# A change to a kernel

A Trainium2 kernel in raw Bass. Each change is traced through the code before it is run; then its result is given, and at the end why.

## The inputs

From the reference program:

~~~python
kernel_name = 'mk_perceiver_d1_seqx_r2_924c67'
~~~

The reference program's inputs, by name, type and shape:

~~~text
x: float32 [16, 128, 512]
ctx_1024: float32 [16, 2048, 512]
L0_xattn_wq: float32 [512, 512]
L0_xattn_bq: float32 [512]
L0_xattn_wk: float32 [512, 512]
L0_xattn_bk: float32 [512]
L0_xattn_wv: float32 [512, 512]
L0_xattn_bv: float32 [512]
L0_xattn_wo: float32 [512, 512]
L0_xattn_bo: float32 [512]
L0_attn_ln1_scale: float32 [512]
L0_attn_ln1_bias: float32 [512]
L0_attn_wq: float32 [512, 16, 32]
L0_attn_wk: float32 [512, 16, 32]
L0_attn_wv: float32 [512, 16, 32]
L0_attn_wo: float32 [16, 32, 512]
L0_attn_ln2_scale: float32 [512]
L0_attn_ln2_bias: float32 [512]
L0_attn_w1: float32 [512, 2048]
L0_attn_b1: float32 [2048]
L0_attn_w2: float32 [2048, 512]
L0_attn_b2: float32 [512]
L0_ffn_w_gate: float32 [1408, 512]
L0_ffn_w_up: float32 [1408, 512]
L0_ffn_w_down: float32 [512, 1408]
~~~

## The kernel

This version passes the check below. Parts that the changes do not touch are left out, as marked.

~~~python
import numpy as np
import concourse.bass as bass
from concourse import mybir
from contextlib import ExitStack
F32 = mybir.dt.float32
F32R = mybir.dt.float32r
ACT = mybir.ActivationFunctionType
ALU = mybir.AluOpType
AX = mybir.AxisListType
P = 128
B, S, D = 16, 128, 512
KEYS = 2048
NH, DH = 16, 32
DC = D // P
HG = P // DH
# ... lines 16 to 20 left out
START = 1
# ... lines 22 to 60 left out
    return nc.Fori(start, end, engines=[eng.engine], hint_back_edge=True)
# ... lines 62 to 66 left out
def norm_stats(dve, src, st, eps, chain, before, var_ready):
# ... lines 68 to 73 left out
    dve.tensor_scalar(st[:, 8:9], st[:, 6:7], 0.5, None, ALU.mult).then_inc(chain, 1)
    dve.tensor_scalar(st[:, 7:8], st[:, 7:8], 1.0 / D, eps, ALU.mult, ALU.add).then_inc(chain, 1)
    dve.tensor_scalar(st[:, 10:11], st[:, 10:11], st[:, 10:11], 0.25, ALU.mult, ALU.mult).then_inc(chain, 1)
# ... lines 77 to 80 left out
def q_stage(nc, sc, bank, x, wq, bq, q_all, id_t, raw):
# ... lines 82 to 101 left out
    stored = [sc.sem(f"q_stored{k}") for k in range(2)]
# ... lines 103 to 111 left out
    def store(sp, m):
        for g in range(DC):
            sp.wait_ge(q_ready, START + m * DC + (g + 1))
            sp.dma_start(q_v[m][g], q_out[:, g % 2]).then_inc(stored[g % 2], 16)
    def await_stored(eng, m):
        for k in range(2):
            eng.wait_ge(stored[k], START + 32 * (m + 1))
# ... lines 119 to 129 left out
    def weights_hi(act):
        act.wait_ge(w_loaded, START + 16)
        for c in range(DC):
            act.activation(w[0][:, c], raw[:, c], ACT.Copy).then_inc(w_hi, 1)
# ... lines 134 to 136 left out
    def turned_hi(act, m):
        for j in range(MT):
            act.wait_ge(turned, START + m * MT + (j + 1))
            act.activation(yT[0][:, :, j * S:(j + 1) * S], tr[:, j].rearrange("p (c s) -> p c s", c=DC),
                           ACT.Copy).then_inc(yT_hi, 1)
    def scaled_out(act, m):
        for g in range(DC):
            act.wait_ge(projected, START + m * DC + (g + 1))
            if m or g >= 2:
                act.wait_ge(stored[g % 2], START + m * 32 + 16 * (g // 2))
            act.activation(q_out[:, g % 2].rearrange("p j s -> p (j s)"), pr[:, g % 2], ACT.Identity,
                           bias=bs_t[:, g:g + 1], scale=scale).then_inc(q_ready, 1)
    def normalise(dve, m):
# ... lines 150 to 155 left out
        for j in range(MT):
            dve.wait_ge(rstd_ready, START + (MT + m if m else j + 1))
            dve.tensor_scalar(y_t[:, j], x_t[:, j], st[:, j, 8:9], rstd[:, j:j + 1],
                              ALU.subtract, ALU.mult).then_inc(y_ready, 1)
# ... lines 160 to 163 left out
    def turned_lo(dve, m):
        for j in range(MT):
            dve.wait_ge(yT_hi, START + m * MT + (j + 1))
            hi = yT[0][:, :, j * S:(j + 1) * S]
            dve.tensor_tensor(yT[1][:, :, j * S:(j + 1) * S], tr[:, j].rearrange("p (c s) -> p c s", c=DC),
                              hi.bitcast(F32), ALU.subtract).then_inc(yT_ready, 1)
# ... lines 170 to 187 left out
    q.load_x, q.load_weights, q.store, q.await_stored = load_x, load_weights, store, await_stored
    q.w_loaded, q.w_ready, q.w_hi, q.b_loaded, q.bias_ready = w_loaded, w_ready, w_hi, b_loaded, bias_ready
    q.x_loaded, q.chain, q.var_ready, q.rstd_ready, q.y_ready = x_loaded, chain, var_ready, rstd_ready, y_ready
    q.turned, q.yT_hi, q.projected, q.q_ready, q.stored = turned, yT_hi, projected, q_ready, stored
# ... lines 192 to 194 left out
    q.normalise, q.weights_lo, q.turned_lo = normalise, weights_lo, turned_lo
    q.turn, q.project, q.await_out, q.yT_ready = turn, project, await_out, yT_ready
    return q
def await_count(eng, sem, value):
    if not isinstance(value, int) or value > 0:
# ... lines 200 to 202 left out
class Tile:
    def __init__(self, n, k):
        self.n, self.k = n, k
    def back(self, d):
        return Tile(self.n + (self.k - d) // UNROLL, (self.k - d) % UNROLL)
    def count(self, per=1, plus=0):
        return self.n * (UNROLL * per) + (self.k * per + plus)
    def ring(self, n):
        return self.k % n
    def exists(self):
        return not isinstance(self.n, int) or 0 <= self.n < B // UNROLL
def pipeline(nc, eng, step, depth, first=0):
    for k in range(first, UNROLL):
        step(Tile(0, k))
    with looped(nc, eng, 1, B // UNROLL) as n:
        for k in range(UNROLL):
# ... lines 219 to 224 stand in the diff
    stage = Stage()
    eps_k = 0.001
    weights = (wo, *w_qkv, wo2)
    w_t = [[sc.at(f"s_w{n}_{k}", [P, DC, D], F32R, kb + 8 * k) for k in range(2)]
           for n, kb in enumerate((107, 123, 155, 171, 33))]
    w_raw = sc.at("s_w_raw", [P, 2, DC, D], F32, 139)
    rows = {name: sc.at(f"s_{name}", [P, D], F32, kb)
            for name, kb in (("bo", 199), ("s1", 201), ("b1", 203), ("s2", 97), ("b2", 99))}
    causal = sc.at("s_causal", [P, S], F32, 205)
    half = sc.at("s_half", [P, 1], F32, 205.5)
# ... lines 235 to 256 left out
    bank = [banks[:, k] for k in (0, 7, 6, 2, 3, 4, 5, 1)]
# ... lines 258 to 263 left out
    x1_ready, u_ready, xu_ready = sc.sem("s_x1_ready"), sc.sem("s_u_ready"), sc.sem("s_xu_ready")
# ... lines 265 to 278 left out
    def load_weights(sp, n):
        await_count(sp, w_ready, n - 1)
        sp.dma_start(w_raw[:, n % 2], weights[n]).then_inc(wload[n % 2], 16)
    def load_first_rows(sp):
        for name, src in (("bo", bo), ("s1", ln1[0]), ("b1", ln1[1])):
            sp.dma_start(rows[name][:], src.to_broadcast([P, D])).then_inc(rows_loaded, 16)
    def load_last_rows(sp):
        for name, src in (("s2", ln2[0]), ("b2", ln2[1])):
            sp.dma_start(rows[name][:], src.to_broadcast([P, D])).then_inc(rows_loaded, 16)
    def load_tile(sp, s):
        await_count(sp, attT_lo, s.count(plus=-1))
# ... lines 290 to 297 stand in the diff
                stage.after.load_first(sp)
            elif drain(s) is not None:
                stage.after.load_weights(sp, drain(s) + 1)
            e = s.back(4)
            if e.exists():
                sp.wait_ge(r_ready, START + e.count(plus=1))
                sp.dma_start(resid_v[e.n][e.k], r_out[:, e.ring(2)]).then_inc(r_stored[e.ring(2)], 16)
                sp.wait_ge(z_ready, START + e.count(plus=1))
                sp.dma_start(y2_v[e.n][e.k], z_out[:, e.ring(2)]).then_inc(z_stored[e.ring(2)], 16)
        pipeline(nc, sp, step, 4, first=2)
    def constants(pool):
# ... lines 309 to 316 left out
    def pool_step(pool, s):
        if s.exists():
            pool.wait_ge(x_loaded[s.ring(2)], START + s.back(s.ring(2)).count(8, 16))
            await_count(pool, x1_ready, s.count(plus=-1))
# ... lines 321 to 324 left out
            rsqrt(pool, 1, s)
            pool.wait_ge(yn_ready, START + s.count(plus=1))
            pool.tensor_tensor(ys[:], yn[:], rows["s1"][:], ALU.mult).then_inc(ys_ready, 1)
            pool.wait_ge(ys_ready, START + s.count(plus=1))
            await_count(pool, t2, s.count(plus=-1))
            pool.tensor_tensor(y[:, s.ring(2)], ys[:], rows["b1"][:], ALU.add).then_inc(y_ready, 1)
        e = s.back(3)
        if e.exists():
            rsqrt(pool, 2, e)
            pool.wait_ge(zn_ready, START + e.count(plus=1))
            pool.tensor_tensor(zs[:], zn[:], rows["s2"][:], ALU.mult).then_inc(zs_ready, 1)
# ... lines 336 to 343 stand in the diff
        pipeline(nc, pool, step, 3, first=1)
    def weights_hi(act, n):
        act.wait_ge(wload[n % 2], START + 16 * (n // 2 + 1))
        act.activation(w_t[n][0][:], w_raw[:, n % 2], ACT.Copy).then_inc(w_hi, 1)
    def input_hi(act, s):
        act.wait_ge(att_loaded[s.ring(2)], START + s.back(s.ring(2)).count(8, 16))
        await_count(act, m1, s.count())
        act.activation(attT[0][:], att_t[:, s.ring(2)], ACT.Copy).then_inc(attT_hi, 1)
    def act_step(act, s):
        e = s.back(1)
        if e.exists():
            act.wait_ge(t2, START + e.count(plus=1))
            act.activation(yT[0][:], bank[1], ACT.Copy).then_inc(yT_hi, 1)
        e = s.back(3)
        if e.exists():
            act.wait_ge(an_ready, START + e.count(plus=1))
            await_count(act, m3, e.count())
            act.activation(anT[0][:], an[:], ACT.Copy).then_inc(anT_hi, 1)
        e = s.back(1)
        if e.exists():
# ... lines 364 to 367 left out
            act.activation(v_t[:, e.ring(2)], bank[7], ACT.Copy).then_inc(v_ready, 1)
            act.wait_ge(t3, START + e.count(2, 1))
            act.activation(qT[:], bank[5], ACT.Copy).then_inc(qT_ready, 1)
    def scalar(act):
# ... lines 372 to 386 left out
        act_step(act, Tile(0, 1))
# ... lines 388 to 391 left out
    def normalise(dve, k, dst, src, s, done):
        dve.wait_ge(rstd_ready[k], START + s.count(plus=1))
        dve.tensor_scalar(dst, src, st[:, k, 8:9], rstd[:, k:k + 1], ALU.subtract, ALU.mult).then_inc(done, 1)
# ... lines 395 to 397 left out
    def mask_products(dve, e, n):
# ... lines 399 to 401 left out
        dve.tensor_tensor(am[:, j], bank[3 + j].rearrange("p (g s) -> p g s", g=DC), mask,
                          ALU.mult).then_inc(am_ready, 1)
# ... lines 404 to 406 left out
    def input_norm(dve, s):
# ... lines 408 to 410 left out
        dve.tensor_tensor(x1[:], bank[2], xbo[:, s.ring(2)], ALU.add).then_inc(x1_ready, 1)
        dve.wait_ge(x1_ready, START + s.count(plus=1))
        stats(dve, 0, x1[:], s)
        normalise(dve, 0, u[:, s.k], x1[:], s, u_ready)
        dve.wait_ge(u_ready, START + s.count(plus=1))
        stats(dve, 1, u[:, s.k], s)
        await_count(dve, ys_ready, s.count())
        normalise(dve, 1, yn[:], u[:, s.k], s, yn_ready)
    def turned_lo(dve, e):
        dve.wait_ge(yT_hi, START + e.count(plus=1))
# ... lines 421 to 427 stand in the diff
            dve.wait_ge(nd, START + e.count(plus=1))
            dve.reciprocal(rden[:], bank[4]).then_inc(rden_ready, 1)
            dve.wait_ge(rden_ready, START + e.count(plus=1))
            await_count(dve, anT_lo, e.count())
            dve.tensor_tensor(an[:], bank[3], rden[:], ALU.mult).then_inc(an_ready, 1)
        if drain(s) == 1:
            for j in range(3):
                stage.after.input_lo(dve, 0, j, stage.after.first_tr[j])
        if drain(s) == 2:
            stage.after.hidden_lo(dve, 0, 0)
# ... lines 438 to 462 left out
            dve.wait_ge(m3, START + e.count(plus=1))
            dve.tensor_tensor(xm[:], bank[2], u[:, e.k], ALU.add).then_inc(xm_ready, 1)
            dve.wait_ge(xu_ready, START + e.count(plus=1))
            await_count(dve, r_stored[e.ring(2)], e.back(e.ring(2)).count(8))
            dve.tensor_tensor(r_out[:, e.ring(2)], bank[2], xu[:, e.k], ALU.add).then_inc(r_ready, 1)
            dve.wait_ge(xm_ready, START + e.count(plus=1))
            stats(dve, 2, xm[:], e)
            await_count(dve, zs_ready, e.count())
            normalise(dve, 2, zn[:], xm[:], e, zn_ready)
        e = s.back(1)
# ... lines 473 to 480 stand in the diff
        dve_step(dve, Tile(0, 1))
        weights_lo(dve, 4)
        pipeline(nc, dve, step, 3, first=2)
    def transposes(pe, dst, src, done):
        for c in range(DC):
            mm = pe.transpose(dst[:, c * P:(c + 1) * P], src[:, c * P:(c + 1) * P], id_t[:])
        mm.then_inc(done, 1)
    def query_keys(pe, e, first):
        for g in range(DC):
            cols = slice(g * P, (g + 1) * P)
# ... lines 491 to 495 left out
    def product(pe, dst, lhs, n, e, done):
        w = w_t[n]
        if isinstance(e.n, int) and e.n == 0 and e.k == 0:
# ... lines 499 to 503 left out
    def input_product(pe, s):
        pe.wait_ge(attT_lo, START + s.count(plus=1))
        await_count(pe, r_ready, s.back(3).count())
        product(pe, bank[2], attT, 0, s, m1)
    def turn_input(pe, e):
        pe.wait_ge(y_ready, START + e.count(plus=1))
        await_count(pe, k_ready, e.count())
        transposes(pe, bank[1], y[:, e.ring(2)], t2)
    def queries(pe, e):
        pe.wait_ge(yT_lo, START + e.count(plus=1))
        await_count(pe, q_ready, e.count())
        product(pe, bank[0], yT, 1, e, qkv)
    def keys_values(pe, e):
        product(pe, bank[1], yT, 2, e, qkv)
        await_count(pe, v_ready, e.count())
        product(pe, bank[7], yT, 3, e, qkv)
    def turn_features(pe, e):
        pe.wait_ge(q_ready, START + e.count(plus=1))
        await_count(pe, am_ready, e.count(HG))
# ... lines 523 to 528 stand in the diff
            if e.exists():
                turn_input(pe, e)
            e = s.back(2)
            if e.exists():
                pe.wait_ge(qT_ready, START + e.count(plus=1))
                pe.wait_ge(kT_ready, START + e.count(plus=1))
                query_keys(pe, e, 0)
            if drain(s) == 1:
                pe.wait_ge(v_ready, START + B)
                for j in range(3):
                    stage.after.turn(pe, 0, j, stage.after.first_tr[j])
            if s.exists():
                input_product(pe, s)
            e = s.back(1)
            if e.exists():
                queries(pe, e)
# ... lines 545 to 552 left out
            if e.exists():
                pe.wait_ge(anT_hi, START + e.count(plus=1))
                pe.wait_ge(anT_lo, START + e.count(plus=1))
                pe.wait_ge(x1_ready, START + (s.count(plus=1) if s.exists() else B))
# ... lines 557 to 560 left out
            if e.exists():
                keys_values(pe, e)
# ... lines 563 to 568 left out
                        mm = pe.matmul(bank[3][j * DH:(j + 1) * DH, g * P:(g + 1) * P],
                                       v_t[:, e.ring(2), g * P + j * DH:g * P + (j + 1) * DH], am[:, j, g],
                                       start=True, stop=True)
                for j in range(HG):
                    mm = pe.matmul(bank[4][j * DH:(j + 1) * DH, :], ones[:],
                                   am[:, j].rearrange("p g s -> p (g s)"), start=True, stop=True)
                mm.then_inc(nd, 1)
            if drain(s) == 1:
                pe.wait_ge(stage.after.yT_lo, START + MT)
                stage.after.hidden(pe, 0, 0, first=True)
                stage.after.hidden(pe, 0, 1, first=True)
# ... lines 580 to 590 stand in the diff
        load_weights, load_first_rows, load_last_rows, load_tile)
# ... lines 592 to 598 stand in the diff
    stage.qkv, stage.r_ready, stage.xm_ready = qkv, r_ready, xm_ready
    stage.r_stored, stage.z_stored = r_stored, z_stored
    return stage
def attention_phase(nc, x, wq, bq, ctx, wk, bk, wv, bv, ident, wo, bo, ln1, w_qkv, wo2, ln2,
                    q_all, attT, resid, y2, w1, b1, w2, b2, w_ff, x2, wq_ff, out):
    NS = NKC * DC
    ADDS = NS - DC
    LAST = B - 1
    ITEM_BANKS = ((), (5,), (5, 0), (5, 6, 0))
    LAST_BANKS = (5, 6, 0)
# ... lines 609 to 620 left out
    with ExitStack() as stack:
# ... lines 622 to 627 left out
        total = sc.at("x_total", [P, DC, HG, S], F32, 85)
# ... lines 629 to 634 left out
        recip = sc.at("x_recip", [P, D], F32, 101)
# ... lines 636 to 649 left out
        bank = sc.ps("bank", [P, 8, KC])
# ... lines 651 to 658 left out
        m_done, maxed, negated, shift_cols = (
            sc.sem("x_m_done"), sc.sem("x_maxed"), sc.sem("x_negated"), sc.sem("x_shift_cols"))
        turned, shift_ready = sc.sem("x_turned"), sc.sem("x_shift_ready")
        scored, exped, pv_done = sc.sem("x_scored"), sc.sem("x_exped"), sc.sem("x_pv_done")
        paired, summed, added, den_done = sc.sem("x_paired"), sc.sem("x_summed"), sc.sem("x_added"), sc.sem("x_den_done")
        recip_ready, normed, out_ready, stored = (
            sc.sem("x_recip_ready"), sc.sem("x_normed"), sc.sem("x_out_ready"), sc.sem("x_stored"))
        gathered, den_out = sc.sem("x_gathered"), sc.sem("x_den_out")
        q = q_stage(nc, sc, bank, x, wq, bq, q_all, id_t, raw[2])
        late = self_stage(nc, sc, bank, attT, x, wo, bo, ln1, w_qkv, wo2, ln2, resid, y2, id_t, ones)
# ... lines 669 to 674 stand in the diff
            return slice(n * m, (n + 1) * m)
        def add_pairs(eng, i, s):
            eng.wait_ge(exped, START + i * NS + (s + 1))
            eng.wait_ge(summed, START + i * NS + s)
            eng.tensor_tensor(pairs[:], probsT[:, s % 2, :, 0:2], probsT[:, s % 2, :, 2:4], ALU.add).then_inc(paired, 1)
        def add_up(eng, i, s):
            add_pairs(eng, i, s)
            eng.wait_ge(paired, START + i * NS + (s + 1))
            if s < DC:
                eng.wait_ge(den_done, START + i)
                eng.tensor_tensor(total[:, s], pairs[:, :, 0], pairs[:, :, 1], ALU.add).then_inc(summed, 1)
            else:
# ... lines 687 to 689 left out
                eng.tensor_tensor(total[:, s % DC], total[:, s % DC], part[:], ALU.add).then_inc(added, 1)
        block = sc.block(fresh=True)
        @block.sync
        def _(sp):
            def load_ctx(n, c):
                await_count(sp, ctx_ready, n * NKC + c)
                sp.dma_start(ctx_raw[:], ctx[n][c]).then_inc(ctx_loaded, 16)
            def load_q_max(n):
                await_count(sp, m_done, n * NS)
                sp.dma_start(q_max[:], q_all[n].rearrange("g p s -> p g s")).then_inc(q_max_loaded, 16)
            def load_q(i):
                await_count(sp, scored, i * NS)
                sp.dma_start(q_t[:], q_all[i].rearrange("g p s -> p g s")).then_inc(q_loaded, 16)
# ... lines 703 to 708 stand in the diff
                load_ctx(i + 1, 2)
                load_ctx(i + 1, 3)
                if ahead:
                    load_ctx(i + 2, 0)
                load_q(i + 1)
                store(i)
            q.load_x(sp, 0)
            sp.dma_start(id_t[:], ident).then_inc(id_loaded, 16)
            q.load_weights(sp)
            load_ctx(0, 0)
            q.load_x(sp, 1)
            for m in range(B // MT):
                q.store(sp, m)
# ... lines 722 to 730 left out
            q.await_stored(sp, B // MT - 1)
            with looped(nc, sp, 0, B - 2) as i:
                macro(i)
            macro(B - 2, ahead=False)
            sp.wait_ge(v_done, START + B * KT)
            sp.wait_ge(stored, START + 16 * LAST)
            late.load_weights(sp, 0)
            late.load_tile(sp, FIRST)
            late.load_first_rows(sp)
            late.load_weights(sp, 1)
# ... lines 741 to 751 stand in the diff
        def _(pool):
            def split_ctx(n, c):
                pool.wait_ge(ctx_loaded, START + (n * NKC + c + 1) * 16)
                await_count(pool, v_done, n * KT + (c - 1) * TPC)
                pool.tensor_tensor(ctx_t[0][:, c % 2], ctx_raw[:], one[:].to_broadcast([P, DC, KC]),
                                   ALU.mult).then_inc(ctx_hi, 1)
                pool.wait_ge(ctx_hi, START + n * NKC + (c + 1))
                pool.tensor_tensor(ctx_t[1][:, c % 2], ctx_raw[:], ctx_t[0][:, c % 2].bitcast(F32),
                                   ALU.subtract).then_inc(ctx_ready, 1)
            def add_bias(i):
                pool.wait_ge(normed, START + (i + 1))
                pool.wait_ge(stored, START + i * 16)
                pool.tensor_tensor(out_t[:].rearrange("p (g s) -> p g s", g=DC),
                                   recip[:].rearrange("p (g s) -> p g s", g=DC),
                                   bv_t[:].rearrange("p (g o) -> p g o", o=1).to_broadcast([P, DC, S]),
                                   ALU.add).then_inc(out_ready, 1)
            def normalise(i):
                pool.wait_ge(recip_ready, START + (i + 1))
                pool.wait_ge(gathered, START + (i + 1) * NS)
                pool.tensor_tensor(recip[:], acc_t[:].rearrange("p g s -> p (g s)"), recip[:],
                                   ALU.mult).then_inc(normed, 1)
            def macro(i, ahead=True):
# ... lines 774 to 780 left out
                add_bias(i)
# ... lines 782 to 785 left out
            late.constants(pool)
            pool.wait_ge(set_up, START + 3)
            for c in range(NKC):
                q.inverse_root(pool, c)
                if c == 0:
                    pool.wait_ge(q.w_ready, START + DC)
                split_ctx(0, c)
            split_ctx(1, 0)
            pool.wait_ge(loaded, START + 32)
            q.await_stored(pool, B // MT - 1)
            with looped(nc, pool, 0, B - 2) as i:
                macro(i)
            macro(B - 2, ahead=False)
# ... lines 799 to 807 stand in the diff
        def _(act):
            def item(n, kind, c, t, b):
                if kind == "k":
                    act.wait_ge(k_done, START + n * NS + (c * DC + t + 1))
                    act.activation(k_t[:, t, cols(c, KC)], bank[:, b], ACT.Identity,
                                   bias=bk_t[:, t:t + 1]).then_inc(k_ready, 1)
                else:
                    act.wait_ge(v_done, START + n * KT + (c * TPC + t + 1))
                    act.activation(v_t[:, c * TPC + t, :], bank[:, b], ACT.Copy).then_inc(v_ready, 1)
            def exp(i, s):
                act.wait_ge(scored, START + i * NS + (s + 1))
                act.wait_ge(pv_done, START + i * NS + max(s - 1, 0))
# ... lines 820 to 822 left out
            def copy_shift(n):
                act.wait_ge(turned, START + (n + 1))
                act.activation(shift[:], bank[:, 6, 0:S], ACT.Copy).then_inc(shift_ready, 1)
            def copy_den(i):
                act.wait_ge(den_done, START + (i + 1))
                act.wait_ge(recip_ready, START + i)
                act.activation(den_t[:], bank[:, 1], ACT.Copy).then_inc(den_out, 1)
# ... lines 830 to 846 left out
            for n, (sem, w) in enumerate(((wk_loaded, wk_t), (wv_loaded, wv_t))):
                act.wait_ge(sem, START + 16)
                act.activation(w[0][:], raw[n][:], ACT.Copy).then_inc(w_hi, 1)
# ... lines 850 to 859 left out
                    q.turned_hi(act, c + 1)
            with looped(nc, act, 0, LAST) as i:
                macro(i)
            copy_shift(LAST)
            item(LAST, "v", NKC - 1, TPC - 1, 5)
            for s in range(NS):
                exp(LAST, s)
                if s in (3, 5, 7, 9):
                    late.weights_hi(act, (s - 3) // 2)
                if s == 5:
# ... lines 870 to 876 stand in the diff
        @block.vector
        def _(dve):
            def maximum(n, m):
                c, g = divmod(m, DC)
                dve.wait_ge(m_done, START + n * NS + (m + 1))
                dve.tensor_reduce(maxima[:, c, cols(g, HG)], scores, AX.X, ALU.max).then_inc(maxed, HG)
            def maximum_by_head(n, m, banks):
                c, g = divmod(m, DC)
                dve.wait_ge(m_done, START + n * NS + (m + 1))
                for j in range(HG):
                    dve.tensor_reduce(maxima[:, c, g * HG + j:g * HG + j + 1], banks[:, j], AX.X,
                                      ALU.max).then_inc(maxed, 1)
            def gather(i, s):
                g = s % DC
                dve.wait_ge(pv_done, START + i * NS + (s + 1))
                if s == 0:
                    dve.wait_ge(normed, START + i)
# ... lines 894 to 902 left out
                dve.wait_ge(negated, START + (n + 1))
                await_count(dve, turned, n)
                by_row = neg_max[:].rearrange("p (g j) -> p j g", g=DC)
                slots = shift_in[:].rearrange("p (j r) -> p j r", r=DH)
                dve.tensor_copy(slots[:, :, 0:2 * DC:2].bitcast(F32R), by_row).then_inc(shift_cols, 1)
                dve.wait_ge(shift_cols, START + 2 * n + 1)
                dve.tensor_tensor(slots[:, :, 1:2 * DC:2], by_row, slots[:, :, 0:2 * DC:2],
                                  ALU.subtract).then_inc(shift_cols, 1)
            def invert(i):
                dve.wait_ge(den_out, START + (i + 1))
# ... lines 913 to 923 stand in the diff
                        maximum_by_head(i + 1, s - DC, tops)
                    if s:
                        gather(i, s - 1)
                maximum_by_head(i + 1, NS - 4, tops)
                maximum_by_head(i + 1, NS - 3, scores)
                gather(i, NS - 1)
                maximum_by_head(i + 1, NS - 2, scores)
                maximum_by_head(i + 1, NS - 1, tops)
                negate(i + 1)
                invert(i)
            q.normalise(dve, 0)
            q.weights_lo(dve)
            q.turned_lo(dve, 0)
# ... lines 937 to 946 left out
            for c in range(NKC):
# ... lines 948 to 951 left out
                if c < NKC - 1:
                    q.turned_lo(dve, c + 1)
            negate(0)
            with looped(nc, dve, 0, LAST) as i:
                macro(i)
            for s in range(NS):
                if s == NS - 1:
                    late.input_norm(dve, FIRST)
                add_pairs(dve, LAST, s)
                if s in (3, 5, 7, 9):
                    late.weights_lo(dve, (s - 3) // 2)
                if s == 6:
# ... lines 964 to 972 stand in the diff
        def _(pe):
            def item(n, kind, c, t, b):
                if kind == "k":
                    if t == 0:
                        pe.wait_ge(ctx_ready, START + n * NKC + (c + 1))
                    for d in range(DC):
                        mm = split_matmul(pe, bank[:, b], [w[:, d, cols(t, P)] for w in wk_t],
                                          [x[:, c % 2, d] for x in ctx_t], d == 0, d == DC - 1)
                    mm.then_inc(k_done, 1)
                else:
# ... lines 983 to 1003 left out
            def score(i, s):
# ... lines 1005 to 1016 left out
                mm.then_inc(scored, 1)
            def weigh(i, s, last=False):
# ... lines 1019 to 1029 left out
                mm.then_inc(pv_done, 1)
            def denominators(i, b):
                pe.wait_ge(added, START + (i + 1) * ADDS)
                for j in range(HG):
                    mm = pe.matmul(bank[rows(j), b].rearrange("p (g s) -> p g s", g=DC), ones[:], total[:, :, j],
                                   start=True, stop=True)
                mm.then_inc(den_done, 1)
            def sum_up(s):
                if s == 0:
                    await_item(LAST, "v", NKC - 1, TPC - 1)
                pe.wait_ge(paired, START + LAST * NS + (s + 1))
# ... lines 1041 to 1044 left out
                mm.then_inc(summed if s < NS - 1 else den_done, 1)
# ... lines 1046 to 1049 left out
            def macro(i):
# ... lines 1051 to 1053 left out
                for s in range(NS):
# ... lines 1055 to 1065 left out
                    else:
                        pe.wait_ge(den_out, START + i)
# ... lines 1068 to 1140 left out
            with looped(nc, pe, 0, LAST) as i:
                macro(i)
            await_maxed(LAST, NS - 1, 2)
            item(LAST, "v", NKC - 1, TPC - 1, 5)
            pe.wait_ge(den_out, START + LAST)
            for s in range(NS):
                if s:
                    pe.wait_ge(exped, START + LAST * NS + s)
                score(LAST, s)
                if s:
                    weigh(LAST, s - 1, last=True)
                    sum_up(s - 1)
                if s == 8:
# ... lines 1154 to 1159 stand in the diff
HID = 2048
FT = HID // P
FF = 1408
BLOCK = 16
WCOLS = 3 * FF * D // P
QW = 384
QPIECES = WCOLS // QW
QPER = 14
QLINKS = 8
def in_blocks(a):
# ... lines 1170 to 1172 left out
def block_scales(dve, src, sc4, width, chain, before):
# ... lines 1174 to 1177 left out
    dve.tensor_scalar(scl, amax, 1.0 / 6.0, 1e-12, ALU.mult, ALU.max).then_inc(chain, 1)
    dve.wait_ge(chain, before + 2)
    dve.reciprocal(rec, scl).then_inc(chain, 1)
    dve.wait_ge(chain, before + 3)
    dve.tensor_scalar(rec_less, rec, 1.0 - 2.0 ** -23, None, ALU.mult).then_inc(chain, 1)
def to_grid(dve, z, mag, chain, before, done):
# ... lines 1184 to 1188 left out
    dve.scalar_tensor_tensor(out=z, in0=mag, scalar=1.5 * 2.0 ** 22, in1=z, op0=ALU.mult,
                             op1=ALU.add).then_inc(chain, 1)
    dve.wait_ge(chain, before + 3)
    dve.scalar_tensor_tensor(out=z, in0=mag, scalar=-1.5 * 2.0 ** 22, in1=z, op0=ALU.mult,
                             op1=ALU.add).then_inc(done, 1)
def quantise(dve, dst, src, mag, sc4, width, chain, before, rounded, rounded_before):
# ... lines 1195 to 1197 left out
    dve.tensor_tensor(in_blocks(dst), in_blocks(src), spread(sc4[3], nb), ALU.mult).then_inc(chain, 1)
# ... lines 1199 to 1201 left out
    return dve.tensor_tensor(in_blocks(dst), in_blocks(dst), spread(sc4[1], nb), ALU.mult)
FC = FF // P
CHUNKS = ((0, 512), (512, 512), (1024, 384))
def mlp_stage(nc, sc, banks, before, y2, w1, b1, w2, b2, w_ff, resid, x2, wq_ff, id_t):
# ... lines 1206 to 1226 left out
    acc_done, out_ready, stored = sc.sem("m_acc_done"), sc.sem("m_out_ready"), sc.sem("m_stored")
    NM = B // MT
    y_v, r_v, x2_v = (a.rearrange("(m j) s d -> m s j d", j=MT) for a in (y2, resid, x2))
    ff_loaded, ff_stored = [[sc.sem(f"m_ff_{n}{k}") for k in range(2)] for n in ("loaded", "stored")]
# ... lines 1231 to 1237 left out
    stage = Stage()
    AHEAD = 3
    def ff_pieces(m):
        return QPER * m - QPER // 2 if not isinstance(m, int) or m > 0 else 0
    def ff_stores(m, k):
        if isinstance(m, int):
# ... lines 1244 to 1255 left out
    def load_ff(sp, m, n, first=False, last=False):
        await_count(sp, ff_ready, ff_pieces(m) + max(n - 1, 0))
        sp.dma_start(ff_src[:, n % 2], ff_at(ff_v, m, n, first, last)).then_inc(ff_loaded[n % 2], 16)
    def store_ff(sp, m, n, first=False, last=False):
# ... lines 1260 to 1272 left out
        load_ff(sp, 0, 0, first=True)
        load_ff(sp, 0, 1, first=True)
    def sync(sp):
        def macro(m, first=False, last=False):
            if last:
                stage.after.sync_first(sp)
            if not first:
                sp.wait_ge(out_ready, START + m * MT)
                sp.dma_start(r_t[:], r_v[m]).then_inc(r_loaded, 16)
                sp.dma_start(x2_v[m - 1], out_t[:]).then_inc(stored, 16)
# ... lines 1283 to 1322 left out
        sp.dma_start(x2_v[NM - 1], out_t[:]).then_inc(stored, 16)
# ... lines 1324 to 1327 left out
    def gpsimd(pool):
        def add_bias(m, columns):
            pool.wait_ge(r_loaded, START + m * 16 + 16)
            pool.wait_ge(gelu_done, START + m * FT + columns)
            for j in range(MT):
                pool.tensor_tensor(r_t[:, j], r_t[:, j], b2_t[:], ALU.add).then_inc(rb_ready, 1)
        for f in range(AHEAD, FT):
            weights_lo(pool, f)
        pool.wait_ge(loaded, START + 32)
        with looped(nc, pool, 0, NM - 1) as m:
            add_bias(m, FT - 1)
        add_bias(NM - 1, FT - 5)
    def weights_hi(act, f):
# ... lines 1341 to 1347 left out
        for raw, w in weight_halves(f):
            act.activation(w[0][:], raw, ACT.Copy).then_inc(w_hi, 1)
    def input_hi(act, m, j, src):
        act.wait_ge(turned, START + m * MT + (j + 1))
        act.activation(yT[0][:, :, j * S:(j + 1) * S], src.rearrange("p (c s) -> p c s", c=DC),
                       ACT.Copy).then_inc(yT_hi, 1)
    def gelu(act, m, f):
# ... lines 1355 to 1358 left out
        act.activation(hT[0][:, f % 2], hf[:, f % 2], ACT.Copy).then_inc(h_hi, 1)
# ... lines 1360 to 1389 left out
    def vector(dve):
        def macro(m, first=False, last=False):
            for f in range(FT):
                if not first or f >= 2:
                    hidden_lo(dve, m, f)
                if first and LATE <= f < LATE + FIRST_FF:
                    quantise_piece(dve, m, f - LATE)
                if not first and not last and f < QPER:
                    quantise_piece(dve, m, f)
                if last and f in LAST_COLUMNS:
                    quantise_piece(dve, m, LAST_COLUMNS.index(f))
                if last:
                    stage.after.vector_step(dve, f)
            if not last:
                for j in range(MT):
                    input_lo(dve, m + 1, j, tr[j % 2])
            dve.wait_ge(rb_ready, START + m * MT + MT)
            dve.wait_ge(stored, START + m * 16)
            for j in range(MT):
                dve.wait_ge(acc_done, START + m * MT + (j + 1))
                dve.tensor_tensor(out_t[:, j], acc[j], r_t[:, j], ALU.add).then_inc(out_ready, 1)
        macro(0, first=True)
        with looped(nc, dve, 1, NM - 1) as m:
            macro(m)
        macro(NM - 1, last=True)
# ... lines 1415 to 1463 left out
    stage.load_weights, stage.load_first, stage.sync = load_weights, load_first, sync
    stage.weights_lo, stage.gpsimd = weights_lo, gpsimd
    stage.weights_hi, stage.input_hi, stage.gelu, stage.scalar = weights_hi, input_hi, gelu, scalar
    stage.input_lo, stage.hidden_lo, stage.vector = input_lo, hidden_lo, vector
    stage.turn, stage.hidden, stage.tensor = turn, hidden, tensor
    stage.first_tr, stage.yT_lo, stage.loaded = first_tr, yT_lo, loaded
    stage.turned, stage.ff_stored, stage.ff_stores, stage.gelu_done = turned, ff_stored, ff_stores, gelu_done
    stage.rb_ready, stage.acc_done, stage.out_ready, stage.stored = rb_ready, acc_done, out_ready, stored
    return stage
def ffn_stage(nc, sc, banks, before, q, x2, wq_ff, out, id_t):
    NQ = B // MT
# ... lines 1475 to 1491 left out
    bank = [banks[:, k] for k in (1, 4, 7, 0, 2, 3, 6, 5)]
# ... lines 1493 to 1508 left out
    stored, S0 = q.stored, START + 32 * NQ
# ... lines 1510 to 1519 left out
    def opening(s):
        return s.k if isinstance(s.n, int) and s.n == 0 and s.k in (1, 2) else 0
# ... lines 1522 to 1526 left out
    def await_from(eng, sem, base, value):
        if not isinstance(value, int) or value > 0:
# ... lines 1529 to 1554 left out
        await_from(sp, out_ready, O0, s.count(plus=-3))
        sp.dma_start(x_t[:, s.k], x_v[s.n][s.k]).then_inc(x_loaded[s.k], 16)
    def load_first_x(sp, k):
        sp.wait_ge(w_turned, C0 + min(19 + k, WP))
        if k == 0:
            sp.wait_ge(before.stored, START + 16)
        load_x(sp, Tile(0, k))
# ... lines 1562 to 1579 left out
    def sync(sp):
        def step(s):
            if s.exists() and not (isinstance(s.n, int) and s.n == 0):
                load_x(sp, s)
            e = s.back(3)
            if e.exists():
                sp.wait_ge(out_ready, O0 + e.count(plus=1))
                sp.dma_start(out_v[e.n][e.k], out_t[:, e.ring(2)]).then_inc(stored[e.ring(2)], 16)
        load_down(sp, 3)
        load_down(sp, 2)
        sp.wait_ge(before.stored, START + 16 * NQ)
        pipeline(nc, sp, step, 3)
        for k in range(2):
            sp.wait_ge(stored[k], S0 + 8 * B)
    def gpsimd(pool):
        def scaled(dst, src, scale, done):
            nb = scale.shape[-1]
            pool.tensor_tensor(in_blocks(dst), in_blocks(src), spread(scale, nb), ALU.mult).then_inc(done, 1)
        def scale_back(e, g):
            cols = slice(CHUNKS[g][0], sum(CHUNKS[g]))
            pool.wait_ge(h_rounded, START + e.count(3, g + 1))
            scaled(hq[:, e.ring(2), cols], hq[:, e.ring(2), cols], h_scales(g)[1], hq_ready)
        def step(s):
            e1 = s.back(1)
            if s.exists():
                pool.wait_ge(var, V0 + s.count(plus=1))
                pool.tensor_tensor(rstd[:], st[:, 9:10], half[:], ALU.pow).then_inc(rstd_ready, 1)
                pool.wait_ge(x_chain, START + s.count(7, 4))
                await_from(pool, tx, T0, s.count(plus=-1))
                scaled(xq[:, s.ring(2)], xn[:], x_sc4[3][:], zx)
            for g in range(3):
                cols = slice(CHUNKS[g][0], sum(CHUNKS[g]))
                if e1.exists():
                    pool.wait_ge(h_chain, START + e1.count(12, 4 * g + 4))
                    await_count(pool, th, e1.count(3, g - 5))
                    scaled(hq[:, e1.ring(2), cols], h[:, cols], h_scales(g)[3], zh)
                if g == 0 and s.exists():
                    pool.wait_ge(x_rounded, START + s.count(plus=1))
                    scaled(xq[:, s.ring(2)], xq[:, s.ring(2)], x_sc4[1][:], xq_ready)
                if g > 0 and e1.exists():
                    scale_back(e1, g - 1)
            if e1.exists():
                scale_back(e1, 2)
        for k in range(2):
            pool.wait_ge(before.ff_stored[k], START + 16 * before.ff_stores(NQ, k))
        pool.memset(half[:], -0.5).then_inc(set_up, 1)
        pool.wait_ge(set_up, C0 + 1)
        pipeline(nc, pool, step, 2)
    def weights_hi(act, n):
        act.wait_ge(w_turned, C0 + n + 1)
        act.activation(pieces[n][2][0], w_bank[n % 2].rearrange("p (c n) -> p c n", c=DC), ACT.Copy).then_inc(w_hi, 1)
    def down_hi(act, n):
        r, c, count = d_pieces[n]
        act.wait_ge(w_turned, C0 + WP + n + 1)
        act.activation(d_t[:, c:c + count, 0, r * P:(r + 1) * P],
                       d_bank(n)[:, 0:count * P].rearrange("p (c n) -> p c n", c=count),
                       ACT.Copy).then_inc(w_hi, 1)
    def input_hi(act, s, src):
        act.wait_ge(tx, T0 + s.count(plus=1))
        act.activation(xT[s.ring(2)][0][:], src, ACT.Copy).then_inc(xT_hi, 1)
    def scalar_step(act, f):
        for n in steps.get(f, ()):
            weights_hi(act, n)
        if f == FT - 1:
            input_hi(act, Tile(0, 0), w_bank[0])
    def scalar(act):
        def step(s):
            e1, e2 = s.back(1), s.back(2)
            for g in range(3):
# ... lines 1649 to 1654 left out
                if opening(s):
                    if g == 0:
                        act.wait_ge(before.out_ready, START + B)
                    for n in range(2 * g, 2 * g + 2):
                        down_hi(act, 6 * opening(s) - 6 + n)
                        if opening(s) == 1 and n == 4:
                            input_hi(act, s, bank[6])
                if e2.exists():
# ... lines 1663 to 1665 left out
                    act.activation(hT[0][:, c:c + m], bank[4 + b][:, 0:m], ACT.Copy).then_inc(hT_hi, 1)
            if s.exists() and opening(s) != 1:
                input_hi(act, s, bank[6])
            if opening(s) == 1:
                act.wait_ge(before.stored, START + 16 * NQ)
# ... lines 1671 to 1685 left out
    def input_scales(dve, s):
        dve.wait_ge(rstd_ready, R0 + s.count(plus=1))
        dve.tensor_scalar(xn[:], x_t[:, s.k], st[:, 8:9], rstd[:], ALU.subtract, ALU.mult).then_inc(xn_ready, 1)
# ... lines 1689 to 1697 left out
    def vector_step(dve, f):
        for n in steps.get(f, ()):
            weights_lo(dve, n)
        if f == 12:
            input_stats(dve, Tile(0, 0))
        if f == 13:
            input_scales(dve, Tile(0, 0))
        if f == 14:
            input_grid(dve, Tile(0, 0))
        if f == FT - 1:
            input_lo(dve, Tile(0, 0), w_bank[0])
    def vector(dve):
# ... lines 1710 to 1713 left out
        def step(s):
            e1, e2, e3 = (s.back(d) for d in (1, 2, 3))
            if opening(s) == 2:
# ... lines 1717 to 1719 left out
            if opening(s) == 2:
# ... lines 1721 to 1723 left out
            if e3.exists():
                dve.wait_ge(down, O0 + e3.count(plus=1))
                await_from(dve, stored[e3.ring(2)], S0, e3.back(e3.ring(2)).count(8))
                dve.tensor_tensor(out_t[:, e3.ring(2)], bank[7], x_t[:, e3.k], ALU.add).then_inc(out_ready, 1)
            for g in range(3):
                c, m = CHUNKS[g]
                cols = slice(c, c + m)
                if e1.exists():
                    b = (3 * e1.k + g) % 2
                    if opening(s) == 2 and g == 2:
                        down_lo(dve, 10)
                    if opening(s) == 1 and g == 2:
# ... lines 1736 to 1738 left out
                    dve.tensor_tensor(h[:, cols], bank[2 + b][:, 0:m], sg[:, b, 0:m], ALU.mult).then_inc(h_ready, 1)
                if opening(s) == 1:
                    down_lo(dve, 2 * g)
                    down_lo(dve, 2 * g + 1)
                if opening(s) == 2 and g != 1:
# ... lines 1744 to 1757 left out
            if s.exists() and opening(s) != 1:
                input_lo(dve, s, bank[6])
            if opening(s) == 1:
# ... lines 1761 to 1777 left out
    def turn_input(pe, s, dst):
        pe.wait_ge(xq_ready, START + s.count(plus=1))
        await_from(pe, xT_lo, XT0, s.count())
        for c in range(DC):
            mm = pe.transpose(dst[:, c * P:(c + 1) * P], xq[:, s.ring(2), c * P:(c + 1) * P], id_t[:])
        mm.then_inc(tx, 1)
    def tensor_step(pe, f):
        for n in steps.get(f, ()):
            turn_weights(pe, n)
        if f == FT - 1:
            pe.wait_ge(w_lo, W0 + WP)
            turn_input(pe, Tile(0, 0), w_bank[0])
    def tensor(pe):
        def step(s):
            e1, e2 = s.back(1), s.back(2)
            for g in range(3):
                col, m = CHUNKS[g]
                if e1.exists():
# ... lines 1796 to 1800 left out
                    for w, o, done in ((g_t[g], b, gate), (u_t[g], 2 + b, up)):
# ... lines 1802 to 1805 left out
                        if opening(s):
                            pe.wait_ge(before.out_ready, START + B)
                            turn_down(pe, 6 * opening(s) - 6 + 2 * g + (done is up))
                            if opening(s) == 1 and g == 2 and done is gate:
                                turn_input(pe, s, bank[6])
# ... lines 1811 to 1818 left out
            if s.exists() and opening(s) != 1:
                turn_input(pe, s, bank[6])
            if opening(s) == 2:
# ... lines 1822 to 1836 left out
def build_program(nc, a, out):
    q_all = nc.dram_tensor("q_all", [B, DC, P, S], F32, kind="Internal").ap()
    attT = nc.dram_tensor("attT", [B, P, DC * S], F32, kind="Internal").ap()
    resid, y2, x2 = (nc.dram_tensor(n, [B, S, D], F32, kind="Internal").ap() for n in ("resid", "y2", "x2"))
# ... lines 1841 to 1884 left out
~~~

## The check

Each version is built for the chip and then run in the instruction-level simulator with its race detector on. The run must end, and the outputs must be finite and agree with the reference within bounds. A version can fail by a data race, a semaphore race, a deadlock, NaN or inf, wrong values, a read of memory that it has not written, or a refusal by the build. The simulator fills memory that was never written with NaN and refuses most reads of bytes that still belong to an earlier tile.

## Change 1, to the kernel above

~~~diff
--- before.py
+++ after.py
@@ -219,6 +219,8 @@
             step(Tile(n, k))
     for k in range(depth):
         step(Tile(B // UNROLL, k))
+def fourth(s):
+    return isinstance(s.n, int) and (s.n, s.k) == (0, 3)
 def drain(s):
     return s.k if isinstance(s.n, int) and s.n == B // UNROLL else None
 def self_stage(nc, sc, banks, att, x, wo, bo, ln1, w_qkv, wo2, ln2, resid, y2, id_t, ones):
@@ -290,8 +292,10 @@
         sp.dma_start(att_t[:, s.ring(2)], att_v[s.n][s.k]).then_inc(att_loaded[s.ring(2)], 16)
         await_count(sp, xbo_ready, s.count(plus=-1))
         sp.dma_start(x_t[:, s.ring(2)], x_v[s.n][s.k]).then_inc(x_loaded[s.ring(2)], 16)
-    def sync(sp):
+    def sync(sp, store_last):
         def step(s):
+            if fourth(s):
+                store_last()
             if s.exists():
                 load_tile(sp, s)
             if drain(s) == 0:
@@ -336,8 +340,10 @@
             pool.wait_ge(zs_ready, START + e.count(plus=1))
             await_count(pool, z_stored[e.ring(2)], e.back(e.ring(2)).count(8))
             pool.tensor_tensor(z_out[:, e.ring(2)], zs[:], rows["b2"][:], ALU.add).then_inc(z_ready, 1)
-    def gpsimd(pool):
+    def gpsimd(pool, add_last_bias):
         def step(s):
+            if fourth(s):
+                add_last_bias()
             if drain(s) is not None:
                 stage.after.weights_lo(pool, drain(s))
             pool_step(pool, s)
@@ -421,7 +427,7 @@
         dve.tensor_tensor(yT[1][:], bank[1], yT[0][:].bitcast(F32), ALU.subtract).then_inc(yT_lo, 1)
     def dve_step(dve, s):
         e = s.back(1)
-        if e.exists() and not (isinstance(e.n, int) and (e.n, e.k) == (0, 0)):
+        if e.exists():
             turned_lo(dve, e)
         e = s.back(3)
         if e.exists():
@@ -473,8 +479,10 @@
         if e.exists():
             dve.wait_ge(t3, START + e.count(2, 2))
             dve.tensor_scalar(kT[:], bank[6], eps_k, None, ALU.add).then_inc(kT_ready, 1)
-    def vector(dve):
+    def vector(dve, normalise_last):
         def step(s):
+            if fourth(s):
+                normalise_last()
             if s.exists():
                 input_lo(dve, s)
             dve_step(dve, s)
@@ -523,6 +531,12 @@
         transposes(pe, bank[5], phi_q[:], t3)
         pe.wait_ge(k_ready, START + e.count(plus=1))
         transposes(pe, bank[6], relu_k[:], t3)
+    def opening(pe):
+        pe.wait_ge(x1_ready, START + 1)
+        input_product(pe, Tile(0, 1))
+        turn_input(pe, Tile(0, 0))
+        queries(pe, Tile(0, 0))
+        keys_values(pe, Tile(0, 0))
     def tensor(pe):
         def step(s):
             e = s.back(1)
@@ -580,11 +594,6 @@
             e = s.back(1)
             if e.exists():
                 turn_features(pe, e)
-        pe.wait_ge(x1_ready, START + 1)
-        input_product(pe, Tile(0, 1))
-        turn_input(pe, Tile(0, 0))
-        queries(pe, Tile(0, 0))
-        keys_values(pe, Tile(0, 0))
         turn_features(pe, Tile(0, 0))
         pipeline(nc, pe, step, 3, first=2)
     stage.load_weights, stage.load_first_rows, stage.load_last_rows, stage.load_tile = (
@@ -592,7 +601,7 @@
     stage.constants, stage.pool_step, stage.rows_loaded = constants, pool_step, rows_loaded
     stage.weights_hi, stage.input_hi = weights_hi, input_hi
     stage.weights_lo, stage.input_lo, stage.input_norm = weights_lo, input_lo, input_norm
-    stage.turned_lo = turned_lo
+    stage.opening = opening
     stage.input_product = input_product
     stage.sync, stage.gpsimd, stage.scalar, stage.vector, stage.tensor = sync, gpsimd, scalar, vector, tensor
     stage.w_ready, stage.attT_lo, stage.xbo_ready, stage.y_ready = w_ready, attT_lo, xbo_ready, y_ready
@@ -669,6 +678,7 @@
         late.after = mlp_stage(nc, sc, bank, late, y2, w1, b1, w2, b2, w_ff, resid, x2, wq_ff, id_t)
         late.after.after = ffn_stage(nc, sc, bank, late.after, q, x2, wq_ff, out, id_t)
         FIRST, SECOND = Tile(0, 0), Tile(0, 1)
+        last_sums, last_den = (total[:, k].rearrange("p j s -> p (j s)") for k in range(2))
         def rows(j):
             return slice(j * DH, (j + 1) * DH)
         def cols(n, m):
@@ -703,6 +713,9 @@
             def store(i):
                 sp.wait_ge(out_ready, START + (i + 1))
                 sp.dma_start(attT[i], out_t[:]).then_inc(stored, 16)
+            def store_last():
+                store(LAST)
+                sp.wait_ge(stored, START + 16 * B)
             def macro(i, ahead=True):
                 load_ctx(i + 1, 1)
                 load_q_max(i + 1)
@@ -741,11 +754,10 @@
             late.load_tile(sp, SECOND)
             late.load_weights(sp, 2)
             late.load_weights(sp, 3)
-            store(LAST)
+            sp.wait_ge(scored, START + B * NS)
             late.load_last_rows(sp)
             late.load_weights(sp, 4)
-            sp.wait_ge(stored, START + 16 * B)
-            late.sync(sp)
+            late.sync(sp, store_last)
             late.after.sync(sp)
             late.after.after.sync(sp)
         @block.gpsimd
@@ -799,9 +811,8 @@
             pool.wait_ge(late.rows_loaded, START + 48)
             pool.wait_ge(scored, START + B * NS)
             late.pool_step(pool, FIRST)
-            add_bias(LAST)
             pool.wait_ge(late.rows_loaded, START + 80)
-            late.gpsimd(pool)
+            late.gpsimd(pool, lambda: add_bias(LAST))
             late.after.gpsimd(pool)
             late.after.after.gpsimd(pool)
         @block.scalar
@@ -870,7 +881,9 @@
                     late.input_hi(act, FIRST)
                 if s == 11:
                     late.input_hi(act, SECOND)
-            act.wait_ge(pv_done, START + B * NS)
+            act.wait_ge(den_done, START + B)
+            act.activation(last_sums, bank[:, 4], ACT.Copy).then_inc(den_out, 1)
+            act.activation(last_den, bank[:, 5], ACT.Copy).then_inc(den_out, 1)
             late.scalar(act)
             late.after.scalar(act)
             late.after.after.scalar(act)
@@ -913,11 +926,11 @@
                 dve.wait_ge(out_ready, START + i)
                 dve.reciprocal(recip[:], den_t[:]).then_inc(recip_ready, 1)
             def normalise_last():
-                dve.wait_ge(den_done, START + B)
+                dve.wait_ge(den_out, START + B + 1)
                 dve.wait_ge(out_ready, START + LAST)
-                dve.reciprocal(recip[:], bank[:, 5]).then_inc(recip_ready, 1)
+                dve.reciprocal(recip[:], last_den).then_inc(recip_ready, 1)
                 dve.wait_ge(recip_ready, START + B)
-                dve.tensor_tensor(recip[:], bank[:, 4], recip[:], ALU.mult).then_inc(normed, 1)
+                dve.tensor_tensor(recip[:], last_sums, recip[:], ALU.mult).then_inc(normed, 1)
             def macro(i):
                 for s in range(NS):
                     if s >= DC:
@@ -964,9 +977,7 @@
                     late.input_lo(dve, FIRST)
                 if s == 12:
                     late.input_lo(dve, SECOND)
-            late.turned_lo(dve, FIRST)
-            normalise_last()
-            late.vector(dve)
+            late.vector(dve, normalise_last)
             late.after.vector(dve)
             late.after.after.vector(dve)
         @block.tensor
@@ -1154,6 +1165,8 @@
                     late.input_product(pe, FIRST)
             weigh(LAST, NS - 1, last=True)
             sum_up(NS - 1)
+            late.opening(pe)
+            pe.wait_ge(den_out, START + B + 1)
             late.tensor(pe)
             late.after.tensor(pe)
             late.after.after.tensor(pe)
~~~

### Trace

**Step 1, the hunks in order.**
- `fourth(s)`: new predicate, true only for an integer tile (0, 3).
- `late.sync`: takes `store_last`, called at tile (0,3). It touches `out_t`, `attT[15]`, `out_ready`, `stored`.
- `late.gpsimd`: takes `add_last_bias`, called at tile (0,3). It touches `recip`, `out_t`, `normed`.
- `dve_step`: drops the (0,0) exception, so `turned_lo` runs there; bank 7, `yT`.
- `late.vector`: takes `normalise_last`, called at (0,3).
- `opening(pe)`: the five opening PE calls become a function; the old copies go.
- `stage.opening` replaces `stage.turned_lo`.
- `last_sums`, `last_den`: [P, 512] views of `total[:, 0]` and `total[:, 1]`.
- SP tail: `store(LAST)` becomes a wait on `scored`; the `stored` wait moves into `store_last`.
- Pool tail: `add_bias(LAST)` leaves its place between the two `rows_loaded` waits.
- ACT: waits `den_done` instead of `pv_done`, then copies banks 4 and 5 into `total`.
- `normalise_last`: waits `den_out` and reads SBUF.
- DVE and PE tails: order changes; PE waits `den_out` after the opening.

**Step 2, does `fourth` fire once per engine?** SP starts its pipeline at `first=2`, Pool at 1, DVE at 2. Each visits Tile(0,3) in the prologue. Loop tiles have a non-integer `n`; drain tiles have n = B // UNROLL, not 0. The test `(s.n, s.k) == (0, 3)` therefore matches once on each engine.

**Step 3, the `den_out` count.** `copy_den(i)` adds one per item, and PE's `pe.wait_ge(den_out, START + LAST)` shows 15 such increments. The two new copies bring it to START+17. `START + B + 1` is 17 over START-based counting, that is START+17, so DVE and PE wait for both copies. ACT is the only printed incrementer.

**Step 4, are banks 4 and 5 complete when ACT copies them?** The final `sum_up` does `mm.then_inc(summed if s < NS - 1 else den_done, 1)`, after the last `weigh`. The TensorE page of the Trainium skill says matmuls complete in program order, so den_done at START+16 covers both banks. The first later PE writers of physical 4 and 5 are the transposes into `bank[5]` and `bank[6]` in `turn_features(pe, Tile(0, 0))`, now behind `pe.wait_ge(den_out, START + B + 1)`. The opening itself uses late banks 2, 1, 0 and 7, physical 6, 7, 0 and 1. No overlap with 4 or 5.

**Step 5, is `total` free, and is the copy legal?** Its last attention reader is `denominators(14)`, earlier on PE than the final den_done. Item 15 is summed through `pairs` by `sum_up`. Each view is HG × S = 512 fp32, the same as a bank row, and ACT may read PSUM and write SBUF. Both views are written before `normalise_last` reads them. Whether a late buffer overlays 85–93 KiB is in left-out lines.

**Step 6, can the moved calls deadlock?** SP at (0,3) waits `out_ready` 16, which needs Pool's `add_bias(15)` at Pool's (0,3), which needs `normed` 16 from DVE at its (0,3). DVE arrives there after its step (0,2), which uses tiles 0 to 2. SP loads tile 2 in its step (0,2), before `store_last`. The printed steps of Pool and PE for tile 2 need nothing of tile 3. `turned_lo` for (0,0) waits `yT_hi`, which ACT gives after the den copies and PE's `turn_input`, and that precedes PE's own den_out wait. No printed cycle exists; part of ACT's sequence is left out.

**Step 7, is `attT[15]` stored before it is loaded?** `store_last` waits `stored` START+256 on SP at tile 3, and SP itself loads tile 15 much later. That order holds.

**Step 8, what did the removed `store(LAST)` order on SP?** It waited `out_ready` START+16, an increment by Pool's `add_bias(LAST)`. Pool executed `pool.wait_ge(late.rows_loaded, START + 48)` before that. So, before the change, the chain was: Pool passes 48, Pool adds the bias, SP sees out_ready, SP issues `load_last_rows`. Only then could the fourth and fifth DMAs add to `rows_loaded`.

Now SP does `sp.wait_ge(scored, START + B * NS)` and then `late.load_last_rows(sp)`. Does `scored` imply that Pool has passed its wait for 48? `scored` is incremented by PE in `score(15, 15)`. PE's printed waits in that loop are `exped` from ACT, `paired` from DVE, and the like. Pool's printed work after `macro(B - 2)` begins with the 48 wait, then its own wait on `scored`, then `pool_step(FIRST)`. DVE's `input_norm(FIRST)`, which needs Pool's output, stands before `add_pairs(LAST, 15)`, and the final score comes before PE needs that pair. Nothing of Pool's after 48 feeds the final `scored`.

**Step 9, does SP itself know that the first three rows have landed?** `load_first_rows` issues three DMAs with `.then_inc(rows_loaded, 16)`. Afterwards SP waits only on `w_ready` counts for the weight loads, and on `scored`. For SECOND, `xbo_ready` has `count(plus=-1)` of 0, so it gives no wait. None of the others follows the row loads.

**Step 10, the consequence in numbers.** Five DMAs on one semaphore can now be in flight together, adding up to 80. Pool waits for 48. The DMA page says that two DMAs in flight sharing a semaphore make an earlier threshold unsafe: increments of a later transfer fill the count. For example `bo` and `s1` give 32 and `s2` gives 16, reaching 48 while `b1` is not landed; `pool_step(FIRST)` reads `rows["b1"]`. The same page denies FIFO completion per issuing engine. In practice, the first rows are issued many microseconds earlier, so values may come out right, but the wait has no unique set of increments. The wait for 80 is exact; the one for 48 is not.

**Step 11, remaining places.** `s2` and `b2` at 97–101 KiB are written earlier than before, after the last scores rather than after the last bias. `stored` START+240, already awaited by SP, clears item 14's temporaries. Whether `pairs` or another item-15 buffer lies there is left out. `recip` at 101 KiB is outside the rows. The longer lives of `recip` and `out_t` also depend on left-out addresses.

**Step 12, weighing.** Counts, banks and order around the new copies hold. The lost `out_ready` link leaves the increments by `load_last_rows` unordered with Pool's wait for 48 on every schedule, by the printed code. The race detector should report it as a semaphore race. A memory overlay race is possible but unseen, and ranks lower.

Verdict before the run: it fails with a semaphore race (chance of passing: 14 in 100).

### Result

The version passed the check. It also gave the right result on a Trainium2 chip.

## Why change 1 passed

A near version failed with a data race:

~~~text
RaceCondition: Single-core race (core 0)
WRITE(s_s2_108) without proper synchronization with prior op READ(x_q_59) which is PE instruction #16397, but this WRITE is only synchronized with PE instructions through #16380. The current op is SDMA packets on HWDGE queue of SP (qSPDynamicHW) engines 0,1,2,3,4,5,6,7,8,9,10,11,12,13,14,15 (#157 on engine 0).
Prior Instruction I-9664 :  PE Matmult out=[dt.float32@a_bank_set+384:[[4096, 128], [1, 128]]] in=[dt.float32@x_q_59_set+256:[[512, 32], [1, 128]], dt.float32@x_k_49_set+4992:[[8192, 32], [1, 128]]] start_tensor_calc=False stop_tensor_calc=True tile_size=(32, 128) tile_position=(0, 0) 
[cut]
~~~

From that version to this one:

~~~diff
--- before.py
+++ after.py
@@ -755,4 +755,5 @@
             late.load_weights(sp, 2)
             late.load_weights(sp, 3)
+            sp.wait_ge(scored, START + B * NS)
             late.load_last_rows(sp)
             late.load_weights(sp, 4)
~~~

The weakest place is the early `late.load_last_rows(sp)`. It writes `s2`, declared at 97 KiB with `b2` at 99. The near version's message names `s_s2_108` against `x_q_59`, still read by PE matmul #16397, while SP was synchronized only through #16380. The old `store(LAST)` waited for `out_ready`, which followed the last bias, hence `den_done` and every score. The change moves it to tile (0,3). What now protects the write is `sp.wait_ge(scored, START + B * NS)`: 16 × 16 = 256 scores above START, reached by the last `mm.then_inc(scored, 1)`, after which `x_q` has no score left to read. The near version differs by that one line.

The deciding rule comes from the message and the code: the engine that issues a DMA write must be ordered, by a wait as here or otherwise, after each compute engine's last read of the bytes. The new copies hold too: `den_out` reaches 15 + 2 = 17, and DVE and PE wait for it.

The forecast semaphore race on `rows_loaded` was not reported. The printed order speaks against it. `load_weights(sp, 3)` waits for `w_ready` 2, so, if that semaphore counts converted weights (its increments are left out), weight 1 has landed before `load_last_rows` is issued. Weight 1 is loaded after the first three rows on the same queue. By the DMA page a semaphore increment lands only after every earlier write of its SDMA engine, and a 128-partition transfer uses all 16 engines. The first three rows alone then make up the 48. How the checker itself counts is not shown.

The trace in hindsight. Step 8 rightly found that `out_ready` no longer orders Pool's wait for 48 before `load_last_rows`. Step 12 then assumed the detector would flag it "on every schedule". That was not checked: all five row DMAs are issued by SP on one queue, three before the `scored` wait and two after, and the passing run shows no report. Step 9 was wrong that no other wait follows the row loads: the `w_ready` wait in `load_weights(sp, 3)` very likely does, through weight 1. Step 10's example is false too: `s2` cannot give its full 16 before `b1`, issued earlier on the same 16 engines, has landed.

Step 11 is where the real risk lay and it went by too quickly. It noted that `s2` and `b2` are written earlier, but asked about `pairs` rather than the reads that the new line itself names. `sp.wait_ge(scored, START + B * NS)`, put exactly where `store(LAST)` stood, shows that score operands were the bytes to protect, and that the wait covers the last score. Steps 3, 4 and 7 recount correctly.

To carry over. When a store is moved later and its wait leaves with it, find what else on that queue the wait ordered, and check that the replacement wait covers the last compute-engine reader of each buffer that the following DMAs overwrite.
